# A change to a kernel

A Trainium2 kernel in raw Bass. Each change is traced through the code before it is run; then its result is given, and at the end why.

## The inputs

From the reference program:

~~~python
kernel_name = 'mk_dlrm_tower_d1_rec_r8_a581c6'
~~~

The reference program's inputs, by name, type and shape:

~~~text
r_dense_features: float32 [2048, 128]
ids: int32 [2048, 26]
tbl_0: float32 [1250, 128]
tbl_1: float32 [125000, 128]
tbl_2: float32 [12500, 128]
tbl_3: float32 [1250, 128]
tbl_4: float32 [1000, 128]
tbl_5: float32 [1250, 128]
tbl_6: float32 [1250, 128]
tbl_7: float32 [12500, 128]
tbl_8: float32 [1250, 128]
tbl_9: float32 [1000, 128]
tbl_10: float32 [1250, 128]
tbl_11: float32 [1000, 128]
tbl_12: float32 [1000, 128]
tbl_13: float32 [12500, 128]
tbl_14: float32 [1000, 128]
tbl_15: float32 [1250, 128]
tbl_16: float32 [1250, 128]
tbl_17: float32 [12500, 128]
tbl_18: float32 [12500, 128]
tbl_19: float32 [1250, 128]
tbl_20: float32 [1000, 128]
tbl_21: float32 [1000, 128]
tbl_22: float32 [1250, 128]
tbl_23: float32 [12500, 128]
tbl_24: float32 [12500, 128]
tbl_25: float32 [1000, 128]
W_top1: float32 [607, 512]
b_top1: float32 [512]
W_top2: float32 [512, 256]
b_top2: float32 [256]
W_top3: float32 [256, 1]
~~~

## The kernel

This version passes the check below. Parts that the changes do not touch are left out, as marked.

~~~python
from contextlib import ExitStack
import concourse.bass as bass
from concourse import mybir
BATCH, DIM = 2048, 128
ROWS = (1250, 125000, 12500, 1250, 1000, 1250, 1250, 12500, 1250, 1000, 1250, 1000, 1000, 12500, 1000, 1250,
        1250, 12500, 12500, 1250, 1000, 1000, 1250, 12500, 12500, 1000)
FIELDS = len(ROWS)
SHORT, LONG = 1000, 1250
LONGS = [f for f in range(FIELDS) if ROWS[f] == LONG][:1]
ONE_HOT = [f for f in range(FIELDS) if ROWS[f] == SHORT] + LONGS
GATHERED = [f for f in range(FIELDS) if f not in ONE_HOT]
PART_ROWS = 125
EVEN_ROWS = PART_ROWS // 16 * 16
VECTORS = FIELDS + 1
DENSE = VECTORS - 1
PAIRS = VECTORS * (VECTORS - 1) // 2
DELTAS = VECTORS // 2
TILE = 128
TILES = 2
CHUNK = TILES * TILE
CHUNKS = BATCH // CHUNK
ALL_TILES = CHUNKS * TILES
BANK = 512
QUADS = 4
COUPLE = 2
PRODUCT = COUPLE * VECTORS
HALF_ARRAY = 64
PRODUCT_ROWS = HALF_ARRAY + PRODUCT
CHUNK_GROUPS = CHUNK // QUADS
STEP_GROUPS = 8
TILE_STEPS = TILE // QUADS // STEP_GROUPS
CHUNK_STEPS = TILES * TILE_STEPS
BATCH_SIZES = (4, 4, 3, 3, 3)
TILE_ROWS = len(GATHERED)
TILE_BATCHES = len(BATCH_SIZES)
assert sum(BATCH_SIZES) == TILE_ROWS
CHUNK_BATCHES = TILES * TILE_BATCHES
RING = TILES * TILE_ROWS
TILE_SLOTS = 3
PAIR = BANK // CHUNK
HOT = len(ONE_HOT)
HOT_PAIRS = -(-HOT // PAIR)
WIDTHS = [min(PAIR, HOT - PAIR * j) for j in range(HOT_PAIRS)]
PARTS = [ROWS[ONE_HOT[PAIR * j]] // PART_ROWS for j in range(HOT_PAIRS)]
FIRST_PART = [sum(WIDTHS[n] * PARTS[n] for n in range(j)) for j in range(HOT_PAIRS + 1)]
FIRST_MASK = [sum(PARTS[:j]) for j in range(HOT_PAIRS + 1)]
MASKS = FIRST_MASK[-1]
MASK_RING = 8
ID_RING = 5
BANKS = 4
KINDS = [ROWS[SHORT_] // PART_ROWS for SHORT_ in (ONE_HOT[0], ONE_HOT[-1])]
HIDDEN1, HIDDEN2 = 512, 256
PAIR_TILES = 3
PAIR_ROWS = PAIRS // PAIR_TILES
KTILES = PAIR_TILES + 1
MTILES1, MTILES2 = HIDDEN1 // 128, HIDDEN2 // 128
HALVES = 2
STRIP = 32
HALF = CHUNK // HALVES
HALF_GROUPS = CHUNK_GROUPS // HALVES
Y_ROWS = STRIP + 1
WRAP = VECTORS + DELTAS - 1
SLOT = QUADS * CHUNK_GROUPS
SLOTS = VECTORS * WRAP + (VECTORS + 1) * (VECTORS - 1) + 1
FIRST_SLOT = VECTORS * (WRAP - DELTAS)
SCRATCH_DMAS = 2 * QUADS
def tile_batch(b):
    first = sum(BATCH_SIZES[:b])
    return range(first, first + BATCH_SIZES[b])
# ... lines 70 to 72 left out
def part_of(h, k):
    j, m = divmod(h, PAIR)
    return FIRST_PART[j] + m * PARTS[j] + k
def build(nc, dense, ids, ids_of_field, tables, w1, b1, w2, b2, w3, out):
    fp32, fp32r, int32 = mybir.dt.float32, mybir.dt.float32r, mybir.dt.int32
    ALU, ACT = mybir.AluOpType, mybir.ActivationFunctionType
    scratch = [nc.dram_tensor(f"scratch{n}", (SLOTS, QUADS, CHUNK_GROUPS), fp32, kind="Internal").ap()
               for n in range(2)]
    with ExitStack() as ctx:
        def sb(name, shape, dt=fp32):
            return ctx.enter_context(nc.sbuf_tensor(name, shape, dt))
        def ps(name, shape):
            return ctx.enter_context(nc.psum_tensor(name, shape, fp32))
        def sem(name):
            return ctx.enter_context(nc.semaphore(name))
# ... lines 88 to 92 left out
        high = sb("high", [PART_ROWS, FIRST_PART[-1], DIM], fp32r)
        low = sb("low", [PART_ROWS, FIRST_PART[-1], DIM], fp32r)
# ... lines 95 to 97 left out
        dense_sb = sb("dense_sb", [DIM, 2, CHUNK])
        features = sb("features", [128, KTILES, CHUNK])
        w1_sb = sb("w1_sb", [128, KTILES, HIDDEN1])
        w2_sb = sb("w2_sb", [128, MTILES1, HIDDEN2])
        w3_sb = sb("w3_sb", [128, MTILES2])
        b1_sb = sb("b1_sb", [128, MTILES1])
        b2_sb = sb("b2_sb", [128, MTILES2])
        hidden1 = sb("hidden1", [128, MTILES1, CHUNK])
        hidden2 = sb("hidden2", [128, MTILES2, CHUNK])
# ... lines 107 to 112 left out
        def stage(h):
            for place, hs in spare:
                if h in hs:
                    at = sum(PARTS[before // PAIR] for before in hs[:hs.index(h)]) * DIM
                    return place[:, at:at + PARTS[h // PAIR] * DIM].rearrange("p (k d) -> p k d", d=DIM)
        moved = ps("moved", [128, BANK])
        banks = ps("banks", [128, BANKS, BANK])
        mlp = ps("mlp", [128, 2, BANK])
        row_of = ps("row_of", [128, BANK])
        ids_loaded = [sem(f"ids_loaded{n}") for n in range(2)]
        hot_ids_loaded = [sem(f"hot_ids_loaded{n}") for n in range(ID_RING)]
        dense_loaded = [sem(f"dense_loaded{n}") for n in range(2)]
        table_loaded = [sem(f"table_loaded{n}") for n in range(HOT)]
        weights_loaded = sem("weights_loaded")
        constants_made = sem("constants_made")
        rows_loaded = [sem(f"rows_loaded{b}") for b in range(CHUNK_BATCHES)]
        rows_numbered = sem("rows_numbered")
        high_made = sem("high_made")
        low_made = sem("low_made")
        weights_summed = sem("weights_summed")
        mask_made = sem("mask_made")
        mask_used = sem("mask_used")
        pair_kept = sem("pair_kept")
        dense_placed = sem("dense_placed")
        dense_kept = sem("dense_kept")
        batch_ready = sem("batch_ready")
        batch_kept = sem("batch_kept")
        step_ready = sem("step_ready")
        step_kept = sem("step_kept")
        scratch_written = sem("scratch_written")
        pairs_loaded = sem("pairs_loaded")
        first_ready = sem("first_ready")
        first_kept = sem("first_kept")
        second_ready = sem("second_ready")
        second_kept = sem("second_kept")
        y_ready = sem("y_ready")
        y_kept = sem("y_kept")
        out_written = sem("out_written")
        WEIGHTS = 7
        CONSTANTS = 4
# ... lines 153 to 156 left out
            whole = vectors[:, first:first + 1, v:v + 1]
            return bass.AP(whole.tensor, whole.offset,
                           [list(whole.ap[0]), [1, count], [(second - first) * VECTORS, TILES], [VECTORS, TILE]])
        def write_quad(engine, c, q):
            couple, s = divmod(q, COUPLE)
            block_row, block_column = HALF_ARRAY * couple + VECTORS * s, VECTORS * (COUPLE - 1 - s)
            for rows_, columns, slot in (
                ((0, VECTORS - 1), (0, VECTORS - 1), VECTORS * (WRAP - VECTORS + 1)),
                ((DELTAS + 1, VECTORS), (VECTORS - DELTAS, VECTORS), (VECTORS + 1) * (DELTAS + 1)),
            ):
                height, width = rows_[1] - rows_[0], columns[1] - columns[0]
                into = bass.AP(scratch[c % 2].tensor, slot * SLOT + q * CHUNK_GROUPS,
                               [[(VECTORS + 1) * SLOT, height], [VECTORS * SLOT, width], [1, CHUNK_GROUPS]])
                engine.dma_start(into, products[block_row + rows_[0]:block_row + rows_[1],
                                                block_column + columns[0]:block_column + columns[1], :])\
                    .then_inc(scratch_written, 16)
        def second_of(c, m):
            return mlp[:, m, 0:CHUNK] if c < CHUNKS - 2 else banks[:, m, 0:CHUNK]
        def result_of(c):
            return mlp[:, 0, 0:HALF] if c < CHUNKS - 2 else banks[:, MTILES2, 0:HALF]
        block = ctx.enter_context(nc.Block())
        @block.sync
        def _(sp):
# ... lines 180 to 189 left out
            def load_hot_ids(c, j):
                n = c * HOT_PAIRS + j
                if c >= CHUNKS:
                    return
                if n >= ID_RING:
                    c_, j_ = divmod(n - ID_RING, HOT_PAIRS)
                    sp.wait_ge(mask_made, c_ * MASKS + FIRST_MASK[j_ + 1])
                first, size = j * PAIR * CHUNK, WIDTHS[j] * CHUNK
                sp.dma_start(hot_ids[:, n % ID_RING, 0:size],
                             ids_of_field[c:c + 1, first:first + size].broadcast_to([128, size])).then_inc(hot_ids_loaded[n % ID_RING], 16)
# ... lines 200 to 205 left out
            def write_products(c):
                sp.wait_ge(step_kept, (c + 1) * CHUNK_STEPS)
                if c >= 2:
                    sp.wait_ge(pairs_loaded, 16 * (c - 1))
                for q in range(QUADS if c < CHUNKS - 1 else QUADS - 1):
                    write_quad(sp, c, q)
            def load_pairs(c):
                sp.wait_ge(scratch_written, 16 * SCRATCH_DMAS * (c + 1))
                if c:
                    sp.wait_ge(first_ready, MTILES1 * c)
                sp.dma_start(features[0:PAIR_ROWS, 0:PAIR_TILES, :],
                             scratch[c % 2][FIRST_SLOT:FIRST_SLOT + PAIRS, :, :]
                             .rearrange("(k p) q g -> p k (q g)", p=PAIR_ROWS)).then_inc(pairs_loaded, 16)
            def store_y(c):
                if c < 0:
                    return
                sp.wait_ge(y_kept, c + 1)
                for half in range(HALVES):
                    first = c * CHUNK + half * HALF
                    sp.dma_start(out[first:first + HALF, :].rearrange("b o -> o b"),
                                 hidden2[half * STRIP:half * STRIP + 1, 1, 0:HALF]).then_inc(out_written, 16)
            load_ids(0, slice(0, TILES))
            load_hot_ids(0, 0)
            load_table(0)
            load_table(1)
# ... lines 231 to 257 left out
            def chunk(i):
                write_products(i - 1)
                load_pairs(i - 1)
                load_hot_ids(i + 1, 0)
                load_hot_ids(i + 1, 1)
                load_dense(i + 1)
                store_y(i - 2)
                load_hot_ids(i + 1, 2)
                load_hot_ids(i + 1, 3)
                load_hot_ids(i + 1, 4)
            for i in range(1, CHUNKS):
                chunk(i)
            write_products(CHUNKS - 1)
            load_pairs(CHUNKS - 1)
            store_y(CHUNKS - 2)
            store_y(CHUNKS - 1)
            sp.wait_ge(out_written, 16 * HALVES * CHUNKS)
        @block.gpsimd
        def _(pool):
# ... lines 277 to 303 left out
        def _(pe):
            def turn(t, b):
                if t >= ALL_TILES:
                    return
                n = t * TILE_BATCHES + b
                batch = tile_batch(b)
                pe.wait_ge(rows_loaded[t % TILES * TILE_BATCHES + b], (t // TILES + 1) * 16 * len(batch))
                if n:
                    pe.wait_ge(batch_kept, n)
                for m, v in enumerate(batch):
                    last = nc.tensor.transpose(moved[:, m * TILE:(m + 1) * TILE],
                                               rows[:, (t * TILE_ROWS + v) % RING, :], identity[:, :])
                last.then_inc(batch_ready, 1)
# ... lines 317 to 353 left out
            def first_layer(c, m):
                if c < 0:
                    return
                if m == 0:
                    pe.wait_ge(pairs_loaded, 16 * (c + 1))
                    pe.wait_ge(dense_kept, c + 1)
                    if c == 0:
                        pe.wait_ge(weights_summed, 1)
                    elif c < CHUNKS - 1:
                        pe.wait_ge(second_kept, MTILES2 * c)
                        pe.wait_ge(y_kept, c)
                if m >= 2:
                    pe.wait_ge(first_kept, MTILES1 * c + m - 1)
                for k in range(KTILES):
                    height = PAIR_ROWS if k < PAIR_TILES else DIM
# ... lines 369 to 371 left out
            def second_layer(c, m):
                if c < 0:
                    return
                if m == 0:
                    pe.wait_ge(first_kept, MTILES1 * (c + 1))
                for k in range(MTILES1):
                    last = nc.tensor.matmul(second_of(c, m), w2_sb[:, k, m * 128:(m + 1) * 128], hidden1[:, k, :],
                                            start=(k == 0), stop=(k == MTILES1 - 1))
                last.then_inc(second_ready, 1)
            def second_layer_at_once(c):
                if c == CHUNKS - 2:
                    pe.wait_ge(step_kept, CHUNKS * CHUNK_STEPS)
                else:
                    pe.wait_ge(second_kept, MTILES2 * c)
                for k in range(MTILES1):
                    pe.wait_ge(first_kept, MTILES1 * c + k + 1)
                    for m in range(MTILES2):
                        last = nc.tensor.matmul(second_of(c, m), w2_sb[:, k, m * 128:(m + 1) * 128],
                                                hidden1[:, k, :], start=(k == 0), stop=(k == MTILES1 - 1))
                        if k == MTILES1 - 1:
                            last.then_inc(second_ready, 1)
            def last_layer(c):
                if c < 0:
                    return
                if c == CHUNKS - 1:
                    pe.wait_ge(y_kept, c)
                for m in range(MTILES2):
                    pe.wait_ge(second_kept, MTILES2 * c + m + 1)
                    for half in range(HALVES):
                        groups = slice(half * HALF_GROUPS, (half + 1) * HALF_GROUPS)
                        to = half * STRIP
                        last = nc.tensor.matmul(result_of(c)[to:to + 1, :], w3_sb[:, m:m + 1],
                                                hidden2[:, m, :].rearrange("d (q g) -> d q g", q=QUADS)[:, :, groups],
                                                start=(m == 0), stop=(m == MTILES2 - 1),
                                                tile_position=(0, to))
                last.then_inc(y_ready, 1)
            def first_chunk():
                look_up(0, 0)
                turn(0, 0)
# ... lines 411 to 422 left out
                multiply(0, 1)
                turn(1, 3)
                multiply(0, 2)
                turn(1, 4)
                multiply(0, 3)
                multiply(0, 4)
                turn(2, 0)
                multiply(0, 5)
                multiply(0, 6)
                turn(2, 1)
                multiply(0, 7)
            def chunk(i):
                a_now, b_now, a_next = TILES * i, TILES * i + 1, TILES * (i + 1)
                c = i - 1 if i < CHUNKS - 1 else -1
                look_up(i, 0)
                turn(a_now, 2)
                last_layer(i - 2)
                look_up(i, 1)
                turn(a_now, 3)
                look_up(i, 2)
                turn(a_now, 4)
                look_up(i, 3)
                turn(b_now, 0)
                look_up(i, 4)
                turn(b_now, 1)
                first_layer(c, 0)
                multiply(i, 0)
                turn(b_now, 2)
                first_layer(c, 1)
                multiply(i, 1)
                turn(b_now, 3)
                first_layer(c, 2)
                multiply(i, 2)
                turn(b_now, 4)
                first_layer(c, 3)
                multiply(i, 3)
                multiply(i, 4)
                turn(a_next, 0)
                multiply(i, 5)
                second_layer(c, 0)
                multiply(i, 6)
                turn(a_next, 1)
                second_layer(c, 1)
                multiply(i, 7)
            pe.wait_ge(constants_made, CONSTANTS)
            first_chunk()
            for i in range(1, CHUNKS):
                chunk(i)
            for c in (CHUNKS - 2, CHUNKS - 1):
                for m in range(MTILES1):
                    first_layer(c, m)
                second_layer_at_once(c)
                last_layer(c)
        @block.vector
        def _(dve):
            def split(h):
                dve.wait_ge(high_made, h + 1)
                p = slice(part_of(h, 0), part_of(h, PARTS[h // PAIR]))
                nc.vector.tensor_tensor(low[:, p, :], stage(h)[0:PART_ROWS, :, :], high[:, p, :].bitcast(fp32),
                                        ALU.subtract).then_inc(low_made, 1)
            def make_masks(c, j):
                n = c * HOT_PAIRS + j
                dve.wait_ge(hot_ids_loaded[n % ID_RING], 16 * (n // ID_RING + 1))
                for k in range(PARTS[j]):
                    mask = c * MASKS + FIRST_MASK[j] + k
                    if mask >= MASK_RING:
                        dve.wait_ge(mask_used, mask + 1 - MASK_RING)
                    row = sum(KINDS[:KINDS.index(PARTS[j])]) + k
                    size = WIDTHS[j] * CHUNK
                    nc.vector.tensor_tensor(masks[:, mask % MASK_RING, 0:size],
                                            hot_ids[0:PART_ROWS, n % ID_RING, 0:size],
                                            row_of[0:PART_ROWS, row:row + 1].broadcast_to([PART_ROWS, size]),
                                            ALU.is_equal).then_inc(mask_made, 1)
# ... lines 496 to 502 left out
            def keep_dense(c):
                if c:
                    dve.wait_ge(first_ready, MTILES1 * c)
                else:
                    dve.wait_ge(low_made, HOT)
                dve.wait_ge(dense_loaded[c % 2], 16 * (c // 2 + 1))
                nc.vector.tensor_copy(features[:, PAIR_TILES, :].rearrange("d (q g) -> d q g", q=QUADS),
                                      dense_sb[:, c % 2, :].rearrange("d (g q) -> d q g", q=QUADS))\
                    .then_inc(dense_kept, 1)
            dve.wait_ge(constants_made, CONSTANTS)
            nc.vector.tensor_copy(row_of[:, 0:sum(KINDS)], row_of_int[:, :]).then_inc(rows_numbered, 1)
            dve.wait_ge(rows_numbered, 1)
            make_masks(0, 0)
            split(0)
            split(1)
            for j in range(1, HOT_PAIRS):
                for m in range(WIDTHS[j]):
                    split(PAIR * j + m)
                make_masks(0, j)
            place_dense(0)
            dve.wait_ge(weights_loaded, 16 * WEIGHTS)
            nc.vector.tensor_tensor(w1_sb[:, PAIR_TILES, :], w1_sb[:, PAIR_TILES, :], w1_again[:, :],
                                    ALU.add).then_inc(weights_summed, 1)
# ... lines 526 to 534 left out
        def _(act):
            def round_table(h):
                act.wait_ge(table_loaded[h], 32)
                p = slice(part_of(h, 0), part_of(h, PARTS[h // PAIR]))
                nc.scalar.activation(high[:, p, :], stage(h)[0:PART_ROWS, :, :], ACT.Copy).then_inc(high_made, 1)
            def keep_pair(c, j):
                if j == 0 and c >= 1:
                    act.wait_ge(step_ready, c * CHUNK_STEPS)
                act.wait_ge(mask_used, c * MASKS + FIRST_MASK[j + 1])
                nc.scalar.activation(of_chunk(c, TILE_ROWS + j * PAIR, WIDTHS[j]),
                                     banks[:, j % BANKS, 0:WIDTHS[j] * CHUNK]
                                     .rearrange("d (v t s) -> d v t s", v=WIDTHS[j], t=TILES), ACT.Copy)\
                    .then_inc(pair_kept, 1)
# ... lines 548 to 562 left out
            def keep_step(c, s):
                n = c * CHUNK_STEPS + s
                first = s * STEP_GROUPS
                if n == 0:
                    act.wait_ge(low_made, HOT)
                if s == 0 and c:
                    act.wait_ge(scratch_written, 16 * SCRATCH_DMAS * c)
                act.wait_ge(step_ready, n + 1)
                nc.scalar.activation(
                    products[0:PRODUCT_ROWS, ::-1, first:first + STEP_GROUPS].rearrange("p x g -> p g x"),
                    banks[0:PRODUCT_ROWS, s % BANKS, 0:STEP_GROUPS * PRODUCT]
                    .rearrange("p (g x) -> p g x", g=STEP_GROUPS),
                    ACT.Copy).then_inc(step_kept, 1)
            def keep_first(c, m):
                if c < 0:
                    return
                if m == 0 and c:
                    act.wait_ge(second_ready, MTILES2 * c)
                act.wait_ge(first_ready, MTILES1 * c + m + 1)
                nc.scalar.activation(hidden1[:, m, :], mlp[:, m % 2, 0:CHUNK], ACT.Relu, bias=b1_sb[:, m:m + 1])\
                    .then_inc(first_kept, 1)
            def keep_second(c, m):
                if c < 0:
                    return
                if m == 0:
                    if c == 0:
                        act.wait_ge(weights_summed, 1)
                    else:
                        act.wait_ge(out_written, 16 * HALVES * c)
                act.wait_ge(second_ready, MTILES2 * c + m + 1)
                nc.scalar.activation(hidden2[:, m, :], second_of(c, m), ACT.Relu, bias=b2_sb[:, m:m + 1])\
                    .then_inc(second_kept, 1)
            def keep_y(c):
                if c < 0:
                    return
                act.wait_ge(y_ready, c + 1)
                nc.scalar.activation(
                    hidden2[0:Y_ROWS, 1, 0:HALF].rearrange("o (g q) -> o q g", q=QUADS),
                    result_of(c)[0:Y_ROWS, :].rearrange("o (q g) -> o q g", q=QUADS), ACT.Copy).then_inc(y_kept, 1)
            def first_chunk():
                round_table(0)
                round_table(1)
                round_table(2)
                round_table(3)
                keep_pair(0, 0)
                keep_batch(0, 0)
                round_table(4)
                round_table(5)
                keep_pair(0, 1)
                keep_batch(0, 1)
                round_table(6)
                round_table(7)
                keep_pair(0, 2)
                keep_batch(0, 2)
                keep_batch(0, 3)
                round_table(8)
                keep_pair(0, 3)
                keep_batch(0, 4)
                keep_batch(1, 0)
                keep_pair(0, 4)
                keep_batch(1, 1)
                keep_step(0, 0)
                keep_batch(1, 2)
                keep_step(0, 1)
                keep_batch(1, 3)
                keep_step(0, 2)
                keep_batch(1, 4)
                keep_step(0, 3)
                keep_step(0, 4)
                keep_batch(2, 0)
                keep_step(0, 5)
                keep_step(0, 6)
                keep_batch(2, 1)
                keep_step(0, 7)
            def chunk(i):
                a_now, b_now, a_next = TILES * i, TILES * i + 1, TILES * (i + 1)
                c = i - 1 if i < CHUNKS - 1 else -1
                keep_pair(i, 0)
                keep_batch(a_now, 2)
                keep_y(i - 2)
# ... lines 643 to 647 left out
                keep_batch(b_now, 0)
                keep_pair(i, 4)
                keep_batch(b_now, 1)
                keep_first(c, 0)
                keep_step(i, 0)
                keep_batch(b_now, 2)
                keep_first(c, 1)
                keep_step(i, 1)
                keep_batch(b_now, 3)
                keep_first(c, 2)
                keep_step(i, 2)
                keep_batch(b_now, 4)
                keep_first(c, 3)
                keep_step(i, 3)
                keep_step(i, 4)
                keep_batch(a_next, 0)
                keep_step(i, 5)
                keep_second(c, 0)
                keep_step(i, 6)
                keep_batch(a_next, 1)
                keep_second(c, 1)
                keep_step(i, 7)
            first_chunk()
            act.wait_ge(weights_loaded, 16 * WEIGHTS)
            for i in range(1, CHUNKS):
                chunk(i)
            act.wait_ge(step_kept, CHUNKS * CHUNK_STEPS)
            write_quad(act, CHUNKS - 1, QUADS - 1)
            for c in (CHUNKS - 2, CHUNKS - 1):
                for m in range(MTILES1):
                    keep_first(c, m)
                for m in range(MTILES2):
                    keep_second(c, m)
                keep_y(c)
def _w1_order():
    at = {}
    for a in range(VECTORS):
# ... lines 685 to 693 left out
def kernel(**inputs):
# ... lines 695 to 700 left out
    def declare(name, a):
        arrays[f"in_{name}_dram"] = _np.ascontiguousarray(a)
        return nc.dram_tensor(f"in_{name}_dram", a.shape, _mybir.dt.from_np(a.dtype), kind="ExternalInput").ap()
# ... lines 704 to 714 left out
    out = nc.dram_tensor("out_0_dram", (BATCH, 1), _mybir.dt.float32, kind="ExternalOutput").ap()
# ... lines 716 to 719 left out
~~~

## The check

Each version is built for the chip and then run in the instruction-level simulator with its race detector on. The run must end, and the outputs must be finite and agree with the reference within bounds. A version can fail by a data race, a semaphore race, a deadlock, NaN or inf, wrong values, a read of memory that it has not written, or a refusal by the build. The simulator fills memory that was never written with NaN and refuses most reads of bytes that still belong to an earlier tile.

## Change 1, to the kernel above

~~~diff
--- before.py
+++ after.py
@@ -20,6 +20,7 @@
 CHUNK = TILES * TILE
 CHUNKS = BATCH // CHUNK
 ALL_TILES = CHUNKS * TILES
+LAST = CHUNKS - 1
 BANK = 512
 QUADS = 4
 COUPLE = 2
@@ -45,6 +46,7 @@
 FIRST_PART = [sum(WIDTHS[n] * PARTS[n] for n in range(j)) for j in range(HOT_PAIRS + 1)]
 FIRST_MASK = [sum(PARTS[:j]) for j in range(HOT_PAIRS + 1)]
 MASKS = FIRST_MASK[-1]
+COPIED_PARTS = 2 * BANK // DIM
 MASK_RING = 8
 ID_RING = 5
 BANKS = 4
@@ -63,7 +65,8 @@
 SLOT = QUADS * CHUNK_GROUPS
 SLOTS = VECTORS * WRAP + (VECTORS + 1) * (VECTORS - 1) + 1
 FIRST_SLOT = VECTORS * (WRAP - DELTAS)
-SCRATCH_DMAS = 2 * QUADS
+QUAD_DMAS = 2
+SCRATCH_DMAS = QUAD_DMAS * QUADS
 def tile_batch(b):
     first = sum(BATCH_SIZES[:b])
     return range(first, first + BATCH_SIZES[b])
@@ -118,6 +121,7 @@
         moved = ps("moved", [128, BANK])
         banks = ps("banks", [128, BANKS, BANK])
         mlp = ps("mlp", [128, 2, BANK])
+        copied = mlp[:, :, :].rearrange("p a b -> p (a b)").rearrange("p (k d) -> p k d", d=DIM)
         row_of = ps("row_of", [128, BANK])
         ids_loaded = [sem(f"ids_loaded{n}") for n in range(2)]
         hot_ids_loaded = [sem(f"hot_ids_loaded{n}") for n in range(ID_RING)]
@@ -128,6 +132,7 @@
         rows_loaded = [sem(f"rows_loaded{b}") for b in range(CHUNK_BATCHES)]
         rows_numbered = sem("rows_numbered")
         high_made = sem("high_made")
+        table_copied = sem("table_copied")
         low_made = sem("low_made")
         weights_summed = sem("weights_summed")
         mask_made = sem("mask_made")
@@ -140,6 +145,7 @@
         step_ready = sem("step_ready")
         step_kept = sem("step_kept")
         scratch_written = sem("scratch_written")
+        last_written = sem("last_written")
         pairs_loaded = sem("pairs_loaded")
         first_ready = sem("first_ready")
         first_kept = sem("first_kept")
@@ -157,7 +163,9 @@
             whole = vectors[:, first:first + 1, v:v + 1]
             return bass.AP(whole.tensor, whole.offset,
                            [list(whole.ap[0]), [1, count], [(second - first) * VECTORS, TILES], [VECTORS, TILE]])
-        def write_quad(engine, c, q):
+        def write_quad(engine, c, q, written, half=None):
+            groups = slice(0, CHUNK_GROUPS) if half is None else groups_of(half)
+            at = q * CHUNK_GROUPS if half is None else half * HALF + q * HALF_GROUPS
             couple, s = divmod(q, COUPLE)
             block_row, block_column = HALF_ARRAY * couple + VECTORS * s, VECTORS * (COUPLE - 1 - s)
             for rows_, columns, slot in (
@@ -165,15 +173,16 @@
                 ((DELTAS + 1, VECTORS), (VECTORS - DELTAS, VECTORS), (VECTORS + 1) * (DELTAS + 1)),
             ):
                 height, width = rows_[1] - rows_[0], columns[1] - columns[0]
-                into = bass.AP(scratch[c % 2].tensor, slot * SLOT + q * CHUNK_GROUPS,
-                               [[(VECTORS + 1) * SLOT, height], [VECTORS * SLOT, width], [1, CHUNK_GROUPS]])
+                into = bass.AP(scratch[c % 2].tensor, slot * SLOT + at,
+                               [[(VECTORS + 1) * SLOT, height], [VECTORS * SLOT, width],
+                                [1, groups.stop - groups.start]])
                 engine.dma_start(into, products[block_row + rows_[0]:block_row + rows_[1],
-                                                block_column + columns[0]:block_column + columns[1], :])\
-                    .then_inc(scratch_written, 16)
-        def second_of(c, m):
-            return mlp[:, m, 0:CHUNK] if c < CHUNKS - 2 else banks[:, m, 0:CHUNK]
-        def result_of(c):
-            return mlp[:, 0, 0:HALF] if c < CHUNKS - 2 else banks[:, MTILES2, 0:HALF]
+                                                block_column + columns[0]:block_column + columns[1], groups])\
+                    .then_inc(written, 16)
+        def groups_of(half):
+            return slice(half * HALF_GROUPS, (half + 1) * HALF_GROUPS)
+        def samples_of(half):
+            return slice(half * HALF, (half + 1) * HALF)
         block = ctx.enter_context(nc.Block())
         @block.sync
         def _(sp):
@@ -207,8 +216,8 @@
                 sp.wait_ge(step_kept, (c + 1) * CHUNK_STEPS)
                 if c >= 2:
                     sp.wait_ge(pairs_loaded, 16 * (c - 1))
-                for q in range(QUADS if c < CHUNKS - 1 else QUADS - 1):
-                    write_quad(sp, c, q)
+                for q in range(QUADS):
+                    write_quad(sp, c, q, scratch_written)
             def load_pairs(c):
                 sp.wait_ge(scratch_written, 16 * SCRATCH_DMAS * (c + 1))
                 if c:
@@ -224,6 +233,28 @@
                     first = c * CHUNK + half * HALF
                     sp.dma_start(out[first:first + HALF, :].rearrange("b o -> o b"),
                                  hidden2[half * STRIP:half * STRIP + 1, 1, 0:HALF]).then_inc(out_written, 16)
+            def write_last(half):
+                sp.wait_ge(step_kept, LAST * CHUNK_STEPS + (half + 1) * TILE_STEPS)
+                if half == 0:
+                    sp.wait_ge(pairs_loaded, 16 * (LAST - 1))
+                for q in range(QUADS if half == 0 else QUADS - 1):
+                    write_quad(sp, LAST, q, scratch_written, half)
+            def load_last(half):
+                if half:
+                    sp.wait_ge(scratch_written, 16 * (SCRATCH_DMAS * (LAST + 2) - QUAD_DMAS))
+                    sp.wait_ge(last_written, 16 * QUAD_DMAS)
+                else:
+                    sp.wait_ge(scratch_written, 16 * SCRATCH_DMAS * (LAST + 1))
+                    sp.wait_ge(first_ready, MTILES1 * LAST)
+                sp.dma_start(features[0:PAIR_ROWS, 0:PAIR_TILES, samples_of(half)],
+                             scratch[LAST % 2][FIRST_SLOT:FIRST_SLOT + PAIRS, :, :]
+                             .rearrange("(k p) q g -> p k (q g)", p=PAIR_ROWS)[:, :, samples_of(half)])\
+                    .then_inc(pairs_loaded, 16)
+            def store_last(half):
+                first = LAST * CHUNK + half * HALF
+                sp.wait_ge(y_kept, LAST + half + 1)
+                sp.dma_start(out[first:first + HALF, :].rearrange("b o -> o b"),
+                             hidden2[0:1, 1, samples_of(half)]).then_inc(out_written, 16)
             load_ids(0, slice(0, TILES))
             load_hot_ids(0, 0)
             load_table(0)
@@ -267,10 +298,13 @@
                 load_hot_ids(i + 1, 4)
             for i in range(1, CHUNKS):
                 chunk(i)
-            write_products(CHUNKS - 1)
-            load_pairs(CHUNKS - 1)
-            store_y(CHUNKS - 2)
-            store_y(CHUNKS - 1)
+            write_last(0)
+            load_last(0)
+            store_y(LAST - 1)
+            write_last(1)
+            load_last(1)
+            store_last(0)
+            store_last(1)
             sp.wait_ge(out_written, 16 * HALVES * CHUNKS)
         @block.gpsimd
         def _(pool):
@@ -359,7 +393,7 @@
                     pe.wait_ge(dense_kept, c + 1)
                     if c == 0:
                         pe.wait_ge(weights_summed, 1)
-                    elif c < CHUNKS - 1:
+                    else:
                         pe.wait_ge(second_kept, MTILES2 * c)
                         pe.wait_ge(y_kept, c)
                 if m >= 2:
@@ -375,35 +409,57 @@
                 if m == 0:
                     pe.wait_ge(first_kept, MTILES1 * (c + 1))
                 for k in range(MTILES1):
-                    last = nc.tensor.matmul(second_of(c, m), w2_sb[:, k, m * 128:(m + 1) * 128], hidden1[:, k, :],
+                    last = nc.tensor.matmul(mlp[:, m, 0:CHUNK], w2_sb[:, k, m * 128:(m + 1) * 128], hidden1[:, k, :],
                                             start=(k == 0), stop=(k == MTILES1 - 1))
                 last.then_inc(second_ready, 1)
-            def second_layer_at_once(c):
-                if c == CHUNKS - 2:
-                    pe.wait_ge(step_kept, CHUNKS * CHUNK_STEPS)
-                else:
-                    pe.wait_ge(second_kept, MTILES2 * c)
-                for k in range(MTILES1):
-                    pe.wait_ge(first_kept, MTILES1 * c + k + 1)
-                    for m in range(MTILES2):
-                        last = nc.tensor.matmul(second_of(c, m), w2_sb[:, k, m * 128:(m + 1) * 128],
-                                                hidden1[:, k, :], start=(k == 0), stop=(k == MTILES1 - 1))
-                        if k == MTILES1 - 1:
-                            last.then_inc(second_ready, 1)
             def last_layer(c):
                 if c < 0:
                     return
-                if c == CHUNKS - 1:
-                    pe.wait_ge(y_kept, c)
                 for m in range(MTILES2):
                     pe.wait_ge(second_kept, MTILES2 * c + m + 1)
                     for half in range(HALVES):
-                        groups = slice(half * HALF_GROUPS, (half + 1) * HALF_GROUPS)
                         to = half * STRIP
-                        last = nc.tensor.matmul(result_of(c)[to:to + 1, :], w3_sb[:, m:m + 1],
-                                                hidden2[:, m, :].rearrange("d (q g) -> d q g", q=QUADS)[:, :, groups],
+                        last = nc.tensor.matmul(mlp[to:to + 1, 0, 0:HALF], w3_sb[:, m:m + 1],
+                                                hidden2[:, m, :].rearrange("d (q g) -> d q g", q=QUADS)[:, :, groups_of(half)],
                                                 start=(m == 0), stop=(m == MTILES2 - 1),
                                                 tile_position=(0, to))
+                last.then_inc(y_ready, 1)
+            def last_layers(half):
+                firsts, seconds = MTILES1 * (LAST + half), MTILES2 * (LAST + half)
+                for m in range(MTILES1):
+                    if m == 0:
+                        pe.wait_ge(pairs_loaded, 16 * (LAST + half + 1))
+                        if half == 0:
+                            pe.wait_ge(dense_kept, CHUNKS)
+                            pe.wait_ge(second_kept, seconds)
+                            pe.wait_ge(y_kept, LAST)
+                    if m >= 2:
+                        pe.wait_ge(first_kept, firsts + m - 1)
+                    for k in range(KTILES):
+                        height = PAIR_ROWS if k < PAIR_TILES else DIM
+                        last = nc.tensor.matmul(mlp[:, m % 2, 0:HALF], w1_sb[0:height, k, m * 128:(m + 1) * 128],
+                                                features[0:height, k, samples_of(half)],
+                                                start=(k == 0), stop=(k == KTILES - 1))
+                    last.then_inc(first_ready, 1)
+                if half == 0:
+                    pe.wait_ge(step_kept, CHUNKS * CHUNK_STEPS)
+                else:
+                    pe.wait_ge(second_kept, seconds)
+                for k in range(MTILES1):
+                    pe.wait_ge(first_kept, firsts + k + 1)
+                    for m in range(MTILES2):
+                        last = nc.tensor.matmul(banks[:, m, 0:HALF], w2_sb[:, k, m * 128:(m + 1) * 128],
+                                                hidden1[:, k, samples_of(half)],
+                                                start=(k == 0), stop=(k == MTILES1 - 1))
+                        if k == MTILES1 - 1:
+                            last.then_inc(second_ready, 1)
+                if half:
+                    pe.wait_ge(y_kept, LAST + half)
+                for m in range(MTILES2):
+                    pe.wait_ge(second_kept, seconds + m + 1)
+                    last = nc.tensor.matmul(banks[0:1, MTILES2, 0:HALF], w3_sb[:, m:m + 1],
+                                            hidden2[:, m, samples_of(half)],
+                                            start=(m == 0), stop=(m == MTILES2 - 1))
                 last.then_inc(y_ready, 1)
             def first_chunk():
                 look_up(0, 0)
@@ -423,17 +479,46 @@
                 multiply(0, 1)
                 turn(1, 3)
                 multiply(0, 2)
+                multiply(0, 3)
                 turn(1, 4)
-                multiply(0, 3)
                 multiply(0, 4)
-                turn(2, 0)
                 multiply(0, 5)
                 multiply(0, 6)
+                multiply(0, 7)
+            def second_chunk():
+                look_up(1, 0)
+                turn(2, 0)
+                look_up(1, 1)
                 turn(2, 1)
-                multiply(0, 7)
+                look_up(1, 2)
+                turn(2, 2)
+                look_up(1, 3)
+                turn(2, 3)
+                look_up(1, 4)
+                turn(2, 4)
+                first_layer(0, 0)
+                turn(3, 0)
+                multiply(1, 0)
+                first_layer(0, 1)
+                turn(3, 1)
+                multiply(1, 1)
+                first_layer(0, 2)
+                turn(3, 2)
+                multiply(1, 2)
+                first_layer(0, 3)
+                turn(3, 3)
+                multiply(1, 3)
+                second_layer(0, 0)
+                turn(3, 4)
+                second_layer(0, 1)
+                multiply(1, 4)
+                multiply(1, 5)
+                turn(4, 0)
+                multiply(1, 6)
+                multiply(1, 7)
+                turn(4, 1)
             def chunk(i):
                 a_now, b_now, a_next = TILES * i, TILES * i + 1, TILES * (i + 1)
-                c = i - 1 if i < CHUNKS - 1 else -1
                 look_up(i, 0)
                 turn(a_now, 2)
                 last_layer(i - 2)
@@ -445,45 +530,79 @@
                 turn(b_now, 0)
                 look_up(i, 4)
                 turn(b_now, 1)
-                first_layer(c, 0)
+                first_layer(i - 1, 0)
                 multiply(i, 0)
                 turn(b_now, 2)
-                first_layer(c, 1)
+                first_layer(i - 1, 1)
                 multiply(i, 1)
                 turn(b_now, 3)
-                first_layer(c, 2)
+                first_layer(i - 1, 2)
                 multiply(i, 2)
                 turn(b_now, 4)
-                first_layer(c, 3)
+                first_layer(i - 1, 3)
                 multiply(i, 3)
                 multiply(i, 4)
                 turn(a_next, 0)
                 multiply(i, 5)
-                second_layer(c, 0)
+                second_layer(i - 1, 0)
                 multiply(i, 6)
                 turn(a_next, 1)
-                second_layer(c, 1)
+                second_layer(i - 1, 1)
                 multiply(i, 7)
+            def last_chunk():
+                a_now, b_now = TILES * LAST, TILES * LAST + 1
+                look_up(LAST, 0)
+                turn(a_now, 2)
+                last_layer(LAST - 2)
+                look_up(LAST, 1)
+                turn(a_now, 3)
+                look_up(LAST, 2)
+                turn(a_now, 4)
+                look_up(LAST, 3)
+                turn(b_now, 0)
+                look_up(LAST, 4)
+                turn(b_now, 1)
+                first_layer(LAST - 1, 0)
+                multiply(LAST, 0)
+                first_layer(LAST - 1, 1)
+                multiply(LAST, 1)
+                turn(b_now, 2)
+                multiply(LAST, 2)
+                first_layer(LAST - 1, 2)
+                multiply(LAST, 3)
+                turn(b_now, 3)
+                first_layer(LAST - 1, 3)
+                second_layer(LAST - 1, 0)
+                second_layer(LAST - 1, 1)
+                turn(b_now, 4)
+                last_layer(LAST - 1)
+                multiply(LAST, 4)
+                multiply(LAST, 5)
+                multiply(LAST, 6)
+                multiply(LAST, 7)
             pe.wait_ge(constants_made, CONSTANTS)
             first_chunk()
-            for i in range(1, CHUNKS):
+            second_chunk()
+            for i in range(2, LAST):
                 chunk(i)
-            for c in (CHUNKS - 2, CHUNKS - 1):
-                for m in range(MTILES1):
-                    first_layer(c, m)
-                second_layer_at_once(c)
-                last_layer(c)
+            last_chunk()
+            for half in range(HALVES):
+                last_layers(half)
         @block.vector
         def _(dve):
             def split(h):
                 dve.wait_ge(high_made, h + 1)
-                p = slice(part_of(h, 0), part_of(h, PARTS[h // PAIR]))
-                nc.vector.tensor_tensor(low[:, p, :], stage(h)[0:PART_ROWS, :, :], high[:, p, :].bitcast(fp32),
-                                        ALU.subtract).then_inc(low_made, 1)
-            def make_masks(c, j):
+                dve.wait_ge(table_copied, h + 1)
+                for first, last, whole in ((0, COPIED_PARTS, copied), (COPIED_PARTS, PARTS[h // PAIR], stage(h))):
+                    if first < last:
+                        p = slice(part_of(h, first), part_of(h, last))
+                        done = nc.vector.tensor_tensor(low[:, p, :], whole[0:PART_ROWS, first:last, :],
+                                                       high[:, p, :].bitcast(fp32), ALU.subtract)
+                done.then_inc(low_made, 1)
+            def make_masks(c, j, ks=None):
                 n = c * HOT_PAIRS + j
                 dve.wait_ge(hot_ids_loaded[n % ID_RING], 16 * (n // ID_RING + 1))
-                for k in range(PARTS[j]):
+                for k in ks or range(PARTS[j]):
                     mask = c * MASKS + FIRST_MASK[j] + k
                     if mask >= MASK_RING:
                         dve.wait_ge(mask_used, mask + 1 - MASK_RING)
@@ -506,8 +625,9 @@
                 else:
                     dve.wait_ge(low_made, HOT)
                 dve.wait_ge(dense_loaded[c % 2], 16 * (c // 2 + 1))
-                nc.vector.tensor_copy(features[:, PAIR_TILES, :].rearrange("d (q g) -> d q g", q=QUADS),
-                                      dense_sb[:, c % 2, :].rearrange("d (g q) -> d q g", q=QUADS))\
+                halves = 1 if c < LAST else HALVES
+                nc.vector.tensor_copy(features[:, PAIR_TILES, :].rearrange("d (h q g) -> d h q g", h=halves, q=QUADS),
+                                      dense_sb[:, c % 2, :].rearrange("d (h g q) -> d h q g", h=halves, q=QUADS))\
                     .then_inc(dense_kept, 1)
             dve.wait_ge(constants_made, CONSTANTS)
             nc.vector.tensor_copy(row_of[:, 0:sum(KINDS)], row_of_int[:, :]).then_inc(rows_numbered, 1)
@@ -515,10 +635,13 @@
             make_masks(0, 0)
             split(0)
             split(1)
-            for j in range(1, HOT_PAIRS):
-                for m in range(WIDTHS[j]):
-                    split(PAIR * j + m)
-                make_masks(0, j)
+            split(2)
+            for j in range(1, HOT_PAIRS - 1):
+                make_masks(0, j, range(0, 4))
+                split(PAIR * j + 1)
+                make_masks(0, j, range(4, PARTS[j]))
+                split(PAIR * j + 2)
+            make_masks(0, HOT_PAIRS - 1)
             place_dense(0)
             dve.wait_ge(weights_loaded, 16 * WEIGHTS)
             nc.vector.tensor_tensor(w1_sb[:, PAIR_TILES, :], w1_sb[:, PAIR_TILES, :], w1_again[:, :],
@@ -537,6 +660,12 @@
                 act.wait_ge(table_loaded[h], 32)
                 p = slice(part_of(h, 0), part_of(h, PARTS[h // PAIR]))
                 nc.scalar.activation(high[:, p, :], stage(h)[0:PART_ROWS, :, :], ACT.Copy).then_inc(high_made, 1)
+            def copy_table(h):
+                act.wait_ge(table_loaded[h], 32)
+                if h:
+                    act.wait_ge(low_made, h)
+                nc.scalar.activation(copied[0:PART_ROWS, :, :], stage(h)[0:PART_ROWS, 0:COPIED_PARTS, :], ACT.Copy)\
+                    .then_inc(table_copied, 1)
             def keep_pair(c, j):
                 if j == 0 and c >= 1:
                     act.wait_ge(step_ready, c * CHUNK_STEPS)
@@ -590,7 +719,7 @@
                     else:
                         act.wait_ge(out_written, 16 * HALVES * c)
                 act.wait_ge(second_ready, MTILES2 * c + m + 1)
-                nc.scalar.activation(hidden2[:, m, :], second_of(c, m), ACT.Relu, bias=b2_sb[:, m:m + 1])\
+                nc.scalar.activation(hidden2[:, m, :], mlp[:, m, 0:CHUNK], ACT.Relu, bias=b2_sb[:, m:m + 1])\
                     .then_inc(second_kept, 1)
             def keep_y(c):
                 if c < 0:
@@ -598,24 +727,52 @@
                 act.wait_ge(y_ready, c + 1)
                 nc.scalar.activation(
                     hidden2[0:Y_ROWS, 1, 0:HALF].rearrange("o (g q) -> o q g", q=QUADS),
-                    result_of(c)[0:Y_ROWS, :].rearrange("o (q g) -> o q g", q=QUADS), ACT.Copy).then_inc(y_kept, 1)
+                    mlp[0:Y_ROWS, 0, 0:HALF].rearrange("o (q g) -> o q g", q=QUADS), ACT.Copy).then_inc(y_kept, 1)
+            def keep_last(half):
+                firsts, seconds = MTILES1 * (LAST + half), MTILES2 * (LAST + half)
+                samples = samples_of(half)
+                if half == 0:
+                    act.wait_ge(second_ready, seconds)
+                for m in range(MTILES1):
+                    act.wait_ge(first_ready, firsts + m + 1)
+                    nc.scalar.activation(hidden1[:, m, samples], mlp[:, m % 2, 0:HALF], ACT.Relu,
+                                         bias=b1_sb[:, m:m + 1]).then_inc(first_kept, 1)
+                if half == 0:
+                    act.wait_ge(out_written, 16 * HALVES * LAST)
+                for m in range(MTILES2):
+                    act.wait_ge(second_ready, seconds + m + 1)
+                    nc.scalar.activation(hidden2[:, m, samples], banks[:, m, 0:HALF], ACT.Relu,
+                                         bias=b2_sb[:, m:m + 1]).then_inc(second_kept, 1)
+                act.wait_ge(y_ready, LAST + half + 1)
+                nc.scalar.activation(
+                    hidden2[0:1, 1, samples].rearrange("o (g q) -> o q g", q=QUADS),
+                    banks[0:1, MTILES2, 0:HALF].rearrange("o (q g) -> o q g", q=QUADS), ACT.Copy).then_inc(y_kept, 1)
             def first_chunk():
+                copy_table(0)
                 round_table(0)
                 round_table(1)
+                copy_table(1)
                 round_table(2)
+                copy_table(2)
                 round_table(3)
+                copy_table(3)
                 keep_pair(0, 0)
                 keep_batch(0, 0)
                 round_table(4)
+                copy_table(4)
                 round_table(5)
+                copy_table(5)
                 keep_pair(0, 1)
                 keep_batch(0, 1)
                 round_table(6)
+                copy_table(6)
                 round_table(7)
+                copy_table(7)
                 keep_pair(0, 2)
                 keep_batch(0, 2)
                 keep_batch(0, 3)
                 round_table(8)
+                copy_table(8)
                 keep_pair(0, 3)
                 keep_batch(0, 4)
                 keep_batch(1, 0)
@@ -626,17 +783,46 @@
                 keep_step(0, 1)
                 keep_batch(1, 3)
                 keep_step(0, 2)
+                keep_step(0, 3)
                 keep_batch(1, 4)
-                keep_step(0, 3)
                 keep_step(0, 4)
-                keep_batch(2, 0)
                 keep_step(0, 5)
                 keep_step(0, 6)
+                keep_step(0, 7)
+            def second_chunk():
+                keep_pair(1, 0)
+                keep_batch(2, 0)
+                keep_pair(1, 1)
                 keep_batch(2, 1)
-                keep_step(0, 7)
+                keep_pair(1, 2)
+                keep_batch(2, 2)
+                keep_pair(1, 3)
+                keep_batch(2, 3)
+                keep_pair(1, 4)
+                keep_batch(2, 4)
+                keep_first(0, 0)
+                keep_batch(3, 0)
+                keep_step(1, 0)
+                keep_first(0, 1)
+                keep_batch(3, 1)
+                keep_step(1, 1)
+                keep_first(0, 2)
+                keep_batch(3, 2)
+                keep_step(1, 2)
+                keep_first(0, 3)
+                keep_batch(3, 3)
+                keep_step(1, 3)
+                keep_second(0, 0)
+                keep_batch(3, 4)
+                keep_second(0, 1)
+                keep_step(1, 4)
+                keep_step(1, 5)
+                keep_batch(4, 0)
+                keep_step(1, 6)
+                keep_step(1, 7)
+                keep_batch(4, 1)
             def chunk(i):
                 a_now, b_now, a_next = TILES * i, TILES * i + 1, TILES * (i + 1)
-                c = i - 1 if i < CHUNKS - 1 else -1
                 keep_pair(i, 0)
                 keep_batch(a_now, 2)
                 keep_y(i - 2)
@@ -648,37 +834,66 @@
                 keep_batch(b_now, 0)
                 keep_pair(i, 4)
                 keep_batch(b_now, 1)
-                keep_first(c, 0)
+                keep_first(i - 1, 0)
                 keep_step(i, 0)
                 keep_batch(b_now, 2)
-                keep_first(c, 1)
+                keep_first(i - 1, 1)
                 keep_step(i, 1)
                 keep_batch(b_now, 3)
-                keep_first(c, 2)
+                keep_first(i - 1, 2)
                 keep_step(i, 2)
                 keep_batch(b_now, 4)
-                keep_first(c, 3)
+                keep_first(i - 1, 3)
                 keep_step(i, 3)
                 keep_step(i, 4)
                 keep_batch(a_next, 0)
                 keep_step(i, 5)
-                keep_second(c, 0)
+                keep_second(i - 1, 0)
                 keep_step(i, 6)
                 keep_batch(a_next, 1)
-                keep_second(c, 1)
+                keep_second(i - 1, 1)
                 keep_step(i, 7)
+            def last_chunk():
+                a_now, b_now = TILES * LAST, TILES * LAST + 1
+                keep_pair(LAST, 0)
+                keep_batch(a_now, 2)
+                keep_y(LAST - 2)
+                keep_pair(LAST, 1)
+                keep_batch(a_now, 3)
+                keep_pair(LAST, 2)
+                keep_batch(a_now, 4)
+                keep_pair(LAST, 3)
+                keep_batch(b_now, 0)
+                keep_pair(LAST, 4)
+                keep_batch(b_now, 1)
+                keep_first(LAST - 1, 0)
+                keep_step(LAST, 0)
+                keep_first(LAST - 1, 1)
+                keep_step(LAST, 1)
+                keep_batch(b_now, 2)
+                keep_step(LAST, 2)
+                keep_first(LAST - 1, 2)
+                keep_step(LAST, 3)
+                keep_batch(b_now, 3)
+                keep_first(LAST - 1, 3)
+                keep_second(LAST - 1, 0)
+                keep_second(LAST - 1, 1)
+                keep_batch(b_now, 4)
+                keep_y(LAST - 1)
+                keep_step(LAST, 4)
+                keep_step(LAST, 5)
+                keep_step(LAST, 6)
+                keep_step(LAST, 7)
             first_chunk()
             act.wait_ge(weights_loaded, 16 * WEIGHTS)
-            for i in range(1, CHUNKS):
+            second_chunk()
+            for i in range(2, LAST):
                 chunk(i)
+            last_chunk()
             act.wait_ge(step_kept, CHUNKS * CHUNK_STEPS)
-            write_quad(act, CHUNKS - 1, QUADS - 1)
-            for c in (CHUNKS - 2, CHUNKS - 1):
-                for m in range(MTILES1):
-                    keep_first(c, m)
-                for m in range(MTILES2):
-                    keep_second(c, m)
-                keep_y(c)
+            write_quad(act, LAST, QUADS - 1, last_written, 1)
+            for half in range(HALVES):
+                keep_last(half)
 def _w1_order():
     at = {}
     for a in range(VECTORS):
~~~

### Trace

1. The diff in order:
 - New constants: `LAST` = 7, `COPIED_PARTS` = 2·512/128 = 8, `QUAD_DMAS` = 2.
 - `copied` views the two `mlp` banks as [128, 8, 128]. New semaphores are `table_copied` and `last_written`.
 - `write_quad` takes a semaphore and a half. `second_of` and `result_of` go; `groups_of` and `samples_of` arrive.
 - SP: `write_last`, `load_last`, `store_last` and a new tail.
 - PE: `first_layer` always waits for `second_kept` and `y_kept` when c > 0. `last_layers`, `second_chunk` and `last_chunk` are new.
 - DVE: `split` reads `copied`, masks are made in halves, and `keep_dense` permutes by halves for chunk 7.
 - ACT: `copy_table`, `keep_last`, `second_chunk`, `last_chunk`.

2. Sizes. HOT = 9, WIDTHS = 2,2,2,2,1, PARTS = 8,8,8,8,10, CHUNKS = 8, TILE_STEPS = 4, CHUNK_STEPS = 8, HALF = 128, HALF_GROUPS = 32. `copied` fills both 2 KiB banks exactly. `split(8)` does 8 parts from PSUM, then 2 from `stage(8)`. The PSUM operand is the only one of its instruction, so it is legal: the Trainium skill's PSUM page allows VectorE one PSUM tensor input.

3. Can the table start deadlock? `copy_table(h)` waits `low_made` ≥ h, and `split(h)` waits `high_made` and `table_copied` ≥ h+1. ACT runs copy 0, round 0, round 1, copy 1, round 2, copy 2, round 3, copy 3. DVE runs 8 masks, then splits 0, 1, 2, then masks 8–11 (`mask_used` 1–4), split 3, masks 12–15, split 4. `copy_table(4)` needs split 3, whose high part and copy come earlier on ACT. j = 2 gives splits 5 and 6, j = 3 gives 7 and 8, and 10 masks follow. All nine tables are split once and each wait has an earlier producer. The waits inside `look_up` are left out.

4. Does PE overwrite `copied` while it is read? `first_layer(0, 0)` waits `dense_kept` ≥ 1, and `keep_dense(0)` has `dve.wait_ge(low_made, HOT)`. Every `split` is therefore over before `mlp` is reused.

5. Second chunk. PE alternates `look_up(1, j)` with `turn(2, j)`; ACT alternates `keep_pair(1, j)` with `keep_batch(2, j)`. Later, first layer, turn, multiply on PE match `keep_first`, `keep_batch`, `keep_step`. `turn(3, 4)` is n = 19 and `keep_batch(3, 3)` supplies 19. `keep_pair(1, 0)` waits `step_ready` ≥ 8, so writing tile 3 into slot 0 of three follows chunk 0's products. The order closes on the printed lines; the waits of `multiply` and `keep_batch` are left out.

6. Last chunk. `first_layer(6, 0)` waits `second_kept` 12 and `y_kept` 6; `last_layer(5)` and `keep_y(5)` stand earlier. `second_layer(6, 0)` needs `first_kept` 28, and ACT's `keep_first(6, 3)` precedes `keep_second(6, 0)`. `last_layer(6)` needs `second_kept` 13 and 14, which both precede `keep_y(6)`. No cycle appears.

7. Scratch counts. Chunks 0–6 give 56 DMAs, `write_last(0)` 8 (64) and `write_last(1)` 6 (70). `load_last(0)` waits for 16·64, `load_last(1)` for 16·(8·9−2) = 16·70 plus `last_written` 32. SP reaches 64 before issuing the last six, and ACT's two use their own semaphore, so those counts cannot mix. Slot addresses add `half * HALF + q * HALF_GROUPS`, matching the `(h q g)` order of `keep_dense(7)`. The half being loaded and the half being written are disjoint bytes.

8. Tail PSUM and SBUF. `last_layers(0)` waits `step_kept` 64 before writing banks 0 and 1; half 1 waits `second_kept` 16, and `y_kept` 8 before reusing bank 2. `mlp` at half 1 is free because PE already waited `first_kept` 32. `keep_last(0)` waits `second_ready` 14 for `hidden1` and `out_written` 224 for `hidden2`; half 1 uses columns 128–255. The final `out_written` is 14 + 2 = 16 DMAs, equal to `16 * HALVES * CHUNKS`.

9. Now `pairs_loaded`. PE waits `pe.wait_ge(pairs_loaded, 16 * (LAST + half + 1))`: 128 for half 0, 144 for half 1. Loads 0–6 give 112, `load_last(0)` adds 16 and `load_last(1)` adds 16 to the same semaphore. Can the second load be in flight before the first has landed and PE has taken its wait for 128?
 In the ordinary loop, `load_pairs(c)` has `sp.wait_ge(first_ready, MTILES1 * c)`. PE reaches that count only after waiting `pairs_loaded` 16·c, so each load starts after the former one was waited for.
 `load_last(1)` has no such wait. After issuing `load_last(0)`, SP passes `store_y(6)` on `y_kept` 7, `write_last(1)` on `step_kept` 64, then `scratch_written` 70 and `last_written` 32.

10. Does any of those imply that `load_last(0)` landed? `y_kept` 7 comes from `last_layer(6)`, before `last_layers`. `step_kept` 64 comes from `multiply(7, 7)`, also before PE's wait for 128. `scratch_written` and `last_written` come from products and their stores. None depends on `features` half 0. Issuing both on SP gives no completion order: the Trainium skill's DMA page says completion is not FIFO per issuing engine, and that with two DMAs in flight on one semaphore the later one's early engine increments can fill the earlier one's count. From 112, a mixture of 16 increments reaches 128 while part of `features[:, :, 0:128]` is still old.

11. Is another pair like this ordered? The two `store_last` DMAs share `out_written`, but only the final total of 256 is waited for after they start. `keep_last(0)` waits 224 before `y_kept` 8 lets `store_last(0)` start. ACT's wait for `scratch_written` 16·56 precedes `step_kept` 60, which gates `write_last(0)`. These close; `pairs_loaded` does not.

12. Weighing. The start, counts, layouts and PSUM reuse hold on the printed lines. The one open place is PE's wait for 128, which increments of `load_last(1)` can meet, since nothing orders that DMA after the wait. The missing ordering holds on every schedule, even if the first load usually lands earlier. A stale `features` read would be its consequence, so the semaphore race is the forecast first failure.

Verdict before the run: it fails with a semaphore race (chance of passing: 14 in 100).

### Result

The version failed with a semaphore race.

~~~text
SemaphoreRace: SP (I-300) increments semaphore 146:pairs_loaded from 128 to 144 and is not ordered after PE (I-4546)'s wait for it >= 128, which can be met by SP (I-287) (incremented it to 128) and also by this update: on hardware the wait may pass after either.
~~~

## Trying a fix

Steps 9 and 10 found this: SP's I-300 is `load_last(1)`, raising `pairs_loaded` from 128 to 144; I-287 is `load_last(0)`; PE's I-4546 waits for 128. `load_last(1)` must start after the first load has landed, so SP needs that wait. Step 11's other pairs stay ordered.

~~~diff
--- before.py
+++ after.py
@@ -244,4 +244,5 @@
                     sp.wait_ge(scratch_written, 16 * (SCRATCH_DMAS * (LAST + 2) - QUAD_DMAS))
                     sp.wait_ge(last_written, 16 * QUAD_DMAS)
+                    sp.wait_ge(pairs_loaded, 16 * (LAST + 1))
                 else:
                     sp.wait_ge(scratch_written, 16 * SCRATCH_DMAS * (LAST + 1))
~~~

SP now issues the second load only after all 16 increments of the first, so each update to 144 is ordered after those that PE's wait for 128 counts. SP issued the first load earlier and seven loads make 112, so 128 is reachable without the second load and no deadlock arises. The two halves still load apart. The remaining risk is a second fault hidden behind this one, perhaps in left-out lines around the table start or the batches. Chance of passing: 86 in 100.

The patched version passed the check.

The pass confirms that the wait for 128 on SP removes the race; the patched version was not run on a chip. It cures the fault and gives up one overlap: the second load cannot be issued while the first is in flight. The try's "must start after the first load has landed" is too strong, since a semaphore of its own for each half would also do. Its "SP needs that wait" is too strong as well, since a wait that puts the second load after PE's wait would serve.

## Why change 1 failed

For a wait for at least a count, an uncounted increment is safe when it is ordered after the wait, or after the increments that the wait counted. Before the change each chunk had one load, and `sp.wait_ge(first_ready, MTILES1 * c)` put it after PE's wait for the previous one; in `load_last` only half 0 keeps that.

A chip can be harmed: the Trainium skill's DMA page says two DMAs in flight on one semaphore can fill each other's count, so here PE could read stale data in half 0 of `features`. That harm was not run.

The trace in hindsight. The forecast was right, and steps 9 and 10 decided it; both hold. Step 9 asks for a landed first load and for PE's wait taken; the patched version shows that the first alone is enough.

Steps 3 and 5 rest partly on the left-out `look_up`, `multiply` and `keep_batch`. The patched version has the same lines there, and its pass settles their doubts for the check. Step 11's view of `out_written` is settled likewise, as the patch leaves `store_last` alone.

To carry over. When one DMA is split into two that increment one semaphore, and a wait counts the first without the second, check that the second is issued only after the first has landed or after the consumer's wait for it, or that each has its own semaphore.
